# A change to a kernel

A Trainium2 kernel in raw Bass. Each change is traced through the code before it is run; then its result is given, and at the end why.

## The inputs

From the reference program:

~~~python
kernel_name = 'mk_recurrent_d1_jaxref_r8_1110f9'
~~~

The reference program's inputs, by name, type and shape:

~~~text
L0_attn_hidden_states: float32 [4, 512, 256]
L0_attn_qkv_w: float32 [3072, 256]
L0_attn_g_w: float32 [2048, 256]
L0_attn_b_w: float32 [16, 256]
L0_attn_gk_w: float32 [16, 256]
L0_attn_conv_w: float32 [3072, 4]
L0_attn_out_norm_w: float32 [128]
L0_attn_o_w: float32 [256, 2048]
L0_ffn_w1: float32 [704, 256]
L0_ffn_w2: float32 [704, 256]
L0_ffn_w3: float32 [256, 704]
~~~

## The kernel

This version passes the check below. Parts that the changes do not touch are left out, as marked.

~~~python
from contextlib import ExitStack
import concourse.bass as bass
from concourse import mybir
F32 = mybir.dt.float32
BF16 = mybir.dt.bfloat16
I32 = mybir.dt.int32
ALU = mybir.AluOpType
ACT = mybir.ActivationFunctionType
AX = mybir.AxisListType
P = 128
NB = 4
HG = 4
NC = 4
SEQ = NC * P
NG = 4
NI = NB * NG
D = 256
KD = D // P
F = 704
FM = 6
FR = F - (FM - 1) * P
NT = 2 * HG + 2
RSQRT_SEED = float(0x5F3759DF)
OUT_EPS = 1e-5
NEWTON = 3
C_ID, C_STR, C_ONES = 0, 128, 256
C_ALL = 384
C_HXA, C_HXB, C_IND, C_THREE, C_TRI = C_ALL, C_ALL + P, C_ALL + 2 * P, C_ALL + (2 + HG) * P, C_ALL + (3 + HG) * P
# ... lines 29 to 33 left out
class Count:
    def __init__(self, sem, per, step=1, start=0):
        self.sem, self.per, self.step, self.start = sem, per, step, start
    def after(self, n, k):
        return (n * self.per + k) * self.step + self.start
def wait(eng, count, n, k):
    v = count.after(n, k)
    if not isinstance(v, int) or v > count.start:
# ... lines 42 to 62 stand in the diff
    name = stage.rstrip("0123456789")
    j = int(stage[len(name):] or 0)
    if name[0] in "LR":
        return name, j, -1 if name[0] == "R" and j == NC - 1 else 0
    return name, j, -1 if name in BACK else 1
def ring():
    uses = []
    for stage in ORDER["pe"]:
        name, j, shift = parts_of(stage)
        if name in FREED:
            uses.append((stage, FREED[name][0], j if name == "QR" else j + 1, shift < 0))
        elif f"{name}{j}" in FREED:
# ... lines 75 to 79 left out
def bodies(eng, name_, stages, before={}, after={}, last={}):
    def body(k, parity):
        for stage in ORDER[name_]:
# ... lines 83 to 90 left out
            elif n == NI and stage in after:
                after[stage]()
    for k in range(-1, NI + 1):
        body(k, k % 2)
RSQRT_STEPS = 3 + 3 * NEWTON
def rsqrt_steps(dve, sem, done, x, h, y, t):
    dve.wait_ge(sem, done)
    dve.tensor_scalar(h, x, -0.5, None, ALU.mult).then_inc(sem, 1)
    dve.tensor_scalar(y.bitcast(I32), x.bitcast(I32), 1, None, ALU.arith_shift_right).then_inc(sem, 1)
    dve.wait_ge(sem, done + 2)
    dve.tensor_scalar(y.bitcast(I32), y.bitcast(I32), -1.0, RSQRT_SEED, ALU.mult, ALU.add).then_inc(sem, 1)
    for i in range(NEWTON):
        dve.wait_ge(sem, done + 3 + 3 * i)
        dve.tensor_tensor(t, y, y, ALU.mult).then_inc(sem, 1)
        dve.wait_ge(sem, done + 4 + 3 * i)
# ... lines 106 to 112 stand in the diff
            return ctx.enter_context(nc.sbuf_tensor(name, shape, dt))
        def two(name, cols, dt=F32):
            return [sb(f"{name}{j}", [P, cols], dt) for j in range(2)]
# ... lines 116 to 129 stand in the diff
        OB = sb("OB", [P, 4 * SEQ])
        wt = sb("wt", [P, 6, KD, P])
        wot = sb("wot", [P, HG, D])
        cwt = sb("cwt", [P, 6, 4])
        taps4 = sb("taps4", [P, 4 * SEQ])
        xr, cacc = ([taps4[:, (2 * a + j) * SEQ:(2 * a + j + 1) * SEQ] for j in range(2)] for a in range(2))
        th = two("th", SEQ)
        sqr = two("sqr", SEQ)
        VT = sb("VT", [P, SEQ])
        gr = sb("gr", [P, SEQ])
        gsb = VT
        X32, X64 = sb("X32", [P, SEQ]), sb("X64", [P, SEQ])
        RY = sb("RY", [P, SEQ])
        S, o2 = sb("S", [P, SEQ]), sb("o2", [P, SEQ])
        Kh, OT = two("Kh", SEQ), two("OT", SEQ)
        blkB, blkU, blkt = sb("blkB", [P, 32, 32]), sb("blkU", [P, 16, 32]), sb("blkt", [P, 144])
# ... lines 146 to 148 left out
        banks = [ctx.enter_context(nc.psum_tensor(f"bank{j}", [P, 512], F32)) for j in range(8)]
        bX, bZ, bO, bY, bS = banks[3:8]
        def sem(name):
            return ctx.enter_context(nc.semaphore(name))
        def heads(t, c=None):
            a = t[:, :] if c is None else t[:, c * SEQ:(c + 1) * SEQ]
            return a.rearrange("p (h t) -> p h t", h=HG)
# ... lines 156 to 158 left out
        def each(v, n=P):
            return v.unsqueeze(2).to_broadcast([P, v.shape[1], n])
        ident = cs[:, C_ID:C_ID + P]
        X = [QT[t // 8][:, (t % 8) * D:(t % 8 + 1) * D] for t in range(16)]
        bst, mv = SG[0][:, 0:96], SG[0][:, 128:160]
        zs, na, ez, spl = SG[0][:, 256:768], SG[0][:, 768:1280], SG[0][:, 1280:1792], SG[1][:, 0:512]
        gl, lb, Gs, Hs, Ws = (SG[1][:, 512 + 256 * j:768 + 256 * j] for j in range(5))
        rowf = BP[0][:, 0:512]
# ... lines 167 to 179 stand in the diff
                for j in range(4):
                    half = QT[j // 2][:, (j % 2) * 4 * D:(j % 2 + 1) * 4 * D]
                    sp.dma_start(half.rearrange("p (t d) -> p t d", d=D), xv[j]).then_inc(s_x[j], 16)
                sp.dma_start(cs[:, :], cst[:, 0:C_ALL]).then_inc(s_c, 16)
                sp.dma_start(c0, cst[:, C_ALL:C_END]).then_inc(s_c, 16)
                sp.dma_start(bgs, bgk).then_inc(s_bg, 16)
                sp.dma_start(wv[:, :], onw).then_inc(s_bg, 16)
                sp.wait_ge(s_bg, 32)
            @block.gpsimd
            def _(pool):
                for t in (T32, X32, X64, HX, GX):
                    pool.memset(t[:], 0.0).then_inc(s_init, 1)
                pool.memset(acc[:, :], 0.0).then_inc(s_init, 1)
                pool.memset(T64[:, :], 0.0).then_inc(s_init, 1)
                for t in U:
                    pool.memset(t[:, :], 0.0).then_inc(s_init, 1)
                pool.memset(nhalf[:, :], -0.5).then_inc(s_init, 1)
                pool.wait_ge(s_c, 32)
                pool.wait_ge(s_init, 10)
                for c in range(NC):
# ... lines 200 to 206 stand in the diff
                    if t % 4 == 0:
                        dve.wait_ge(s_x[t // 4], 16)
                    dve.bn_stats(bst[:, 6 * t:6 * t + 6], X[t]).then_inc(s_ln, 1)
                for t in range(16):
# ... lines 211 to 215 left out
                dve.tensor_scalar(tx, var, 1e-5, None, ALU.add).then_inc(s_ln, 1)
                rsqrt_steps(dve, s_ln, 33, tx, th_, ty, tt)
                for t in range(16):
                    if t == 0:
                        dve.wait_ge(s_ln, 33 + RSQRT_STEPS)
                    dve.tensor_scalar(X[t], X[t], mv[:, 2 * t:2 * t + 1], ty[:, t:t + 1],
                                      ALU.subtract, ALU.mult).then_inc(s_ln, 1)
# ... lines 223 to 227 left out
            def _(act):
# ... lines 229 to 232 left out
            def _(pe):
                pe.wait_ge(s_c, 32)
                for q in range(8):
                    kk, tq = q // 4, q % 4
                    pe.wait_ge(s_ln, 33 + RSQRT_STEPS + 4 * tq + 4)
                    for j in range(4):
                        mm = pe.transpose(banks[q][:, j * P:(j + 1) * P], X[4 * tq + j][:, kk * P:(kk + 1) * P], ident)
                    mm.then_inc(s_xt, 1)
        FP = FM * P
        raw = [U[0][:, 0:KD * F], wt[:].rearrange("p t k o -> p (t k o)")[:, 0:KD * F]]
# ... lines 243 to 249 left out
        def up(pe, b, m):
# ... lines 251 to 253 left out
            for w in range(2):
                for kk in range(KD):
                    for a in range(3):
                        mm = pe.matmul(banks[3 + 3 * w + m % 2][:, :], w12[w][:, kk, m * P:(m + 1) * P],
                                       parts[a][:, kk, bass.ds(b * SEQ, SEQ)],
                                       start=(kk == 0 and a == 0), stop=(kk == KD - 1 and a == 2))
            mm.then_inc(f_up, 1)
        def up_tanh(act, b, m):
            act.wait_ge(f_up, b * FM + m + 1)
            act.wait_ge(f_hid, b * FM + (m or 1))
            act.activation(th[m % 2][:, :], banks[3 + m % 2][:, :], ACT.Tanh, scale=0.5).then_inc(f_th, 1)
        def hidden(dve, b, m):
            dve.wait_ge(f_th, b * FM + m + 1)
            dve.wait_ge(f_dn, b * NC + 1)
# ... lines 268 to 280 stand in the diff
            eng.dma_start(wt[:, lo:hi], wa[n % NG, :, lo:hi]).then_inc(C[name].sem, 16)
        def gate_weights(eng, n):
            wait(eng, C["proj"], n, 6)
            eng.dma_start(wt[:, 2:6], wa[n % NG, :, 6:NT]).then_inc(C["wg"].sem, 16)
        def taps(eng, n):
            wait(eng, C["conv"], n - 1, 18)
# ... lines 287 to 293 stand in the diff
                eng.dma_start(HX[3:15, :, u, :], rows[256 + 16 * n:272 + 16 * n].rearrange("(c h) a t -> (h a) c t", h=HG)
                              ).then_inc(C["rowl"].sem, 16)
        def bank(name):
            return banks[RING_AT[name] % BANKS]
        def wait_bank(pe, name, n):
            j, m = RING_AT[name] - BANKS, n
            while True:
                if j < 0:
                    j, m = j + len(RING), m - 1
                    if isinstance(m, int) and m < 0:
                        return
                use = RING[j]
                here = use is not None
                if here and isinstance(m, int):
                    here = 2 <= m < NI + 2 if use[3] else m < NI
                if here:
                    wait(pe, C[use[1]], m - 2 if use[3] else m, use[2])
                    return
                j -= BANKS
        def split(pool, q):
            b, kk = q // KD, q % KD
            def go():
                if q == 0:
                    wait(pool, C["o"], NI - 2, 4)
                    wait(pool, C["proj"], NI - 1, NT)
                r = xnT[:, kk, b * SEQ:(b + 1) * SEQ]
                for j in range(3):
                    part = parts[j][:, kk, b * SEQ:(b + 1) * SEQ]
                    if j:
                        pool.wait_ge(f_lo, 5 * q + 2 * j)
                    pool.tensor_copy(part, r).then_inc(f_lo, 1)
                    if j < 2:
                        pool.wait_ge(f_lo, 5 * q + 2 * j + 1)
                        pool.tensor_tensor(r, r, part, ALU.subtract).then_inc(f_lo, 1)
            return go
        with nc.Block() as block:
            @block.tensor
            def _(pe):
                def project(n, p, t):
                    name = f"P{t}" if t < 6 else f"G{t - 6}"
                    if t in (0, 2, 6):
                        wait(pe, C[{0: "wkv", 2: "wq", 6: "wg"}[t]], n, 1)
                    wait_bank(pe, name, n)
                    for kk in range(KD):
                        mm = pe.matmul(bank(name)[:, :], wt[:, t if t < 6 else t - 4, kk, :], xnT[:, kk, bass.ds((n // NG) * SEQ, SEQ)],
                                       start=(kk == 0), stop=(kk == KD - 1))
                    mm.then_inc(C["proj"].sem, 1)
                def gram(n, p, _):
                    wait(pe, C["silu"], n, 1)
                    wait_bank(pe, "GR0", n)
                    for c in range(NC):
                        kc = KT[p][:, c * P:(c + 1) * P]
                        mm = pe.matmul(bank("GR0")[:, c * P:(c + 1) * P], kc, kc, start=True, stop=True)
                    mm.then_inc(C["grp"].sem, 1)
                def rows_of(src, ready, k, name, done):
                    def go(n, p, _):
                        wait(pe, C[ready], n, k)
                        wait_bank(pe, name, n)
                        t = src[p] if isinstance(src, list) else src
                        for c in range(NC):
# ... lines 354 to 366 stand in the diff
                    wait_bank(pe, f"E{c}", n)
                    def late(a):
                        return a.rearrange("p (h u t) -> p u h t", h=HG, u=2)
# ... lines 370 to 378 stand in the diff
                    pe.matmul(bank(f"QK{c}")[:, :], KT[p][:, c * P:(c + 1) * P], QT[p][:, c * SEQ:(c + 1) * SEQ],
                              start=True, stop=True).then_inc(C["qkp"].sem, 1)
                def out_t(n, p, c):
                    wait(pe, C["fs"], n, c + 1)
                    wait_bank(pe, f"OT{c}", n + 2)
                    for h in range(HG):
                        o = c * SEQ + h * P
                        mm = pe.transpose(bank(f"OT{c}")[:, h * P:(h + 1) * P], OB[:, o:o + P], ident)
                    mm.then_inc(C["otp"].sem, 1)
                def out_proj(n, p, c):
                    wait(pe, C["ot"], n, c + 1)
                    wait(pe, C["wol"], n, 1)
                    wait_bank(pe, f"OUT{c}", n + 2)
                    for h in range(HG):
                        mm = pe.matmul(bank(f"OUT{c}")[:, 0:D], OT[c % 2][:, h * P:(h + 1) * P], wot[:, h, :],
                                       start=(h == 0), stop=(h == HG - 1))
                    mm.then_inc(C["outp"].sem, 1)
# ... lines 396 to 399 left out
                def lc(n, p, c):
                    wait(pe, C["tt"], n, 2)
                    wait(pe, C["xe64"], n, c)
                    for j in range(8):
                        mm = pe.matmul(unit(bX, j, 64, 0, 64)[0:64], unit(BP[p], 8 * c + j, P, 64, P), unit(T32, 8 * c + j, 64, 0, 64),
                                       start=True, stop=True)
                    mm.then_inc(C["x32"].sem, 1)
                def ld(n, p, c):
                    wait(pe, C["xe32"], n, c + 1)
                    wait(pe, C["uf"], n, c)
                    for j in range(8):
                        mm = pe.matmul(unit(bZ, j, 64, 0, 64)[0:64], unit(X32, j, 64, 0, 64), odd_blocks(U[p], 8 * c + j), start=True, stop=True)
                    mm.then_inc(C["z32"].sem, 1)
                def le(n, p, c):
                    wait(pe, C["u64"], n, c + 1)
                    wait(pe, C["tt"], n, 4)
                    for j in range(8):
                        mm = pe.matmul(unit(bX, j, 64, 0, 64)[64:P], unit(BP[p], 8 * c + j, P, 32, 96), unit(T64, 8 * c + j, 64, 0, 64),
                                       start=True, stop=True)
                    mm.then_inc(C["x64"].sem, 1)
                def lf(n, p, c):
                    wait(pe, C["xe64"], n, c + 1)
                    for j in range(8):
                        mm = pe.matmul(unit(bZ, j, 64, 0, 64)[0:64], unit(X64, j, 64, 0, 64), unit(U[p], 8 * c + j, P, 64, P),
                                       start=True, stop=True)
                    mm.then_inc(C["z64"].sem, 1)
                def ra(n, p, c):
                    wait(pe, C["s"], n, c)
                    wait(pe, C["oe"], n, c)
                    if n == NI - 1 and c == 2:
                        wait(pe, C["uf"], n, 2)
                        pe.wait_ge(f_sum, 7)
                        ones = cs[:, C_ONES:C_ONES + P]
# ... lines 433 to 435 left out
                    pe.matmul(bO[:, :], KT[p][:, c * P:(c + 1) * P], S[:, :], start=True, stop=True).then_inc(C["ks"].sem, 1)
                def rb(n, p, c):
                    if c:
                        wait(pe, C["rr"], n, c)
                    else:
                        wait(pe, C["vn"], n, 1)
                    wait(pe, C["uf"], n, c // 2 + 1)
                    wait(pe, C["ye"], n, c)
                    for h in range(HG):
                        rhs = RY[:, h * P:(h + 1) * P] if c else Vn[p][:, 0:P]
# ... lines 446 to 451 stand in the diff
                        wait(pe, C["qt"], n, c)
                    else:
                        wait(pe, C["oe"], n, 0)
                    for h in range(HG):
                        if c:
                            pe.matmul(bO[:, h * P:(h + 1) * P], heads(QT[p], c)[:, h, :], S[:, h * P:(h + 1) * P],
                                      start=True, stop=False)
                        mm = pe.matmul(bO[:, h * P:(h + 1) * P], heads(PT[p], c)[:, h, :], RY[:, h * P:(h + 1) * P],
                                       start=(c == 0), stop=True)
                    mm.then_inc(C["o"].sem, 1)
                def rd(n, p, c):
# ... lines 463 to 466 left out
                    for h in range(HG):
                        mm = pe.matmul(bS[:, h * P:(h + 1) * P], Kh[c % 2][:, h * P:(h + 1) * P], RY[:, h * P:(h + 1) * P],
                                       start=True, stop=True)
                    mm.then_inc(C["su"].sem, 1)
                def scalars():
                    for t in range(16):
                        for kk in range(KD):
                            mm = pe.matmul(bX[:, 32 * t:32 * t + 32], xnT[:, kk, t * P:(t + 1) * P], bgs[:, kk, :],
                                           start=(kk == 0), stop=(kk == KD - 1))
                    mm.then_inc(s_z, 1)
                def cumsums():
                    pe.wait_ge(s_g, 8)
                    pe.matmul(bZ[:, 0:256], c0[:, C_TRI - C_ALL:C_TRI - C_ALL + P], gl, start=True, stop=True)
                    pe.matmul(bZ[:, 256:512], cs[:, C_ONES:C_ONES + P], gl, start=True, stop=True).then_inc(s_cum, 1)
                def transpose_rows():
                    pe.wait_ge(s_g, 10)
                    for q, src in enumerate((Gs, Gs, Hs, Hs)):
                        mm = pe.transpose(bO[:, q * P:(q + 1) * P], src[:, (q % 2) * P:(q % 2 + 1) * P], ident)
                    mm.then_inc(s_rt, 1)
# ... lines 486 to 488 left out
                    for m in ms:
                        up(pe, 0, m)
                pe.sem_inc(C["outp"].sem, 1)
                pe.sem_inc(f_dn, 1)
# ... lines 493 to 499 stand in the diff
                                 OUT1=lambda: first_ups(5)))
            @block.scalar
            def _(act):
                def conv_start(n, p, t):
                    if t == 0:
                        wait(act, C["cl"], n, 1)
                    wait(act, C["proj"], n, t + 1)
                    wait(act, C["silu"], n, t - 1)
                    act.copy(xr[t % 2][:, :], bank(f"P{t}")[:, :])
                    act.activation(cacc[t % 2][:, :], bank(f"P{t}")[:, :], ACT.Identity,
                                   scale=cwt[:, t, 3:4]).then_inc(C["raw"].sem, 1)
                    if t == 1 and n < NI - 1:
                        weights(act, n + 1, "wkv", 0, 2)
                    if t == 5:
                        gate_weights(act, n)
                def silu_tanh(n, p, t):
                    wait(act, C["conv"], n, 3 * t + 3)
                    wait(act, C["silu"], n, t - 1)
                    if t < 2:
                        wait(act, C["gate"], n - 1, HG)
                    act.activation(th[t % 2][:, :], cacc[t % 2][:, :], ACT.Tanh, scale=0.5).then_inc(C["th"].sem, 1)
                    if t == 5 and n < NI - 1:
                        taps(act, n + 1)
                def gate_tanh(n, p, h):
                    wait(act, C["proj"], n, 7 + h)
                    if h < 2:
                        wait(act, C["silu"], n, 6)
                    else:
                        wait(act, C["gate"], n, h - 1)
                    act.activation(th[h % 2][:, :], bank(f"G{h}")[:, :], ACT.Tanh, scale=0.5).then_inc(C["th"].sem, 1)
                    if h == 3 and n < NI - 1:
# ... lines 531 to 537 stand in the diff
                def v_rows(n, p, _):
                    wait(act, C["tvp"], n, 1)
                    wait(act, C["kn_"], n, 3)
                    wait(act, C["rr"], n - 2, 3)
                    for c in range(NC):
                        last = act.activation(Vn[p][:, c * P:(c + 1) * P], bank("TV0")[:, c * P:(c + 1) * P], ACT.Identity,
                                              scale=ik[p][:, c:c + 1])
                    last.then_inc(C["vn"].sem, 1)
                def decay(n, p, c):
                    wait(act, C["ep"], n, c + 1)
# ... lines 548 to 557 stand in the diff
                    wait(act, C["x32"], n, c + 1)
                    x, y = (t.rearrange("p (j m u) -> p j m u", j=8, m=2) for t in (bX[0:64, :], X32[:, :]))
                    act.mul(y[32:64, :, 0, :], x[32:64, :, 0, :], -1.0)
                    act.mul(y[96:128, :, 1, :], x[0:32, :, 1, :], -1.0).then_inc(C["xe32"].sem, 1)
# ... lines 562 to 568 left out
                def rb(n, p, c):
                    wait(act, C["y"], n, c + 1)
                    wait(act, C["o"], n, c)
                    act.activation(RY[:, :], bY[:, :], ACT.Identity, scale=rk[p][:, c:c + 1]).then_inc(C["ye"].sem, 1)
                def rc(n, p, c):
                    wait(act, C["o"], n, c + 1)
# ... lines 575 to 588 stand in the diff
                    act.activation(o2[:, :], OB[:, c * SEQ:(c + 1) * SEQ], ACT.Square).then_inc(C["o2"].sem, 1)
                def scale_out(n, p, c):
                    wait(act, C["nf"], n, 1)
                    for h in range(HG):
                        o = OB[:, c * SEQ + h * P:c * SEQ + (h + 1) * P]
                        last = act.activation(o, o, ACT.Identity, scale=fo[:, 4 * c + h:4 * c + h + 1])
                    last.then_inc(C["fs"].sem, 1)
                def softplus():
                    act.wait_ge(s_abs, 1)
                    act.activation(ez, na, ACT.Exp).then_inc(s_exp, 1)
                    act.wait_ge(s_exp, 1)
                    act.activation(ez, ez, ACT.Ln, bias=1.0).then_inc(s_log, 1)
                def decays():
                    act.wait_ge(s_cum, 1)
                    act.activation(eG[:, :], bZ[:, 0:256], ACT.Exp).then_inc(s_eg, 1)
                    act.activation(eGC[:, :], bZ[:, 256:512], ACT.Exp).then_inc(s_eg, 1)
                    act.wait_ge(s_w, 1)
# ... lines 606 to 611 stand in the diff
                    for m in ms:
                        up_tanh(act, 0, m)
# ... lines 614 to 620 stand in the diff
            def _(dve):
                def tap(d):
                    def conv(n, p, t):
                        if d == 1:
                            wait(dve, C["raw"], n, t + 1)
                        else:
                            wait(dve, C["conv"], n, 3 * t + d - 1)
                        a, b = cacc[t % 2], xr[t % 2]
                        dve.scalar_tensor_tensor(a[:, d:SEQ], b[:, 0:SEQ - d], cwt[:, t, 3 - d:4 - d], a[:, d:SEQ],
                                                 ALU.mult, ALU.add).then_inc(C["conv"].sem, 1)
                    return conv
                def silu(n, p, t):
                    wait(dve, C["th"], n, t + 1)
# ... lines 634 to 636 left out
                    elif t == 1:
                        wait(dve, C["tvp"], n - 1, 1)
# ... lines 639 to 643 left out
                    if t >= 2:
                        a, b = (v.rearrange("p (c t) -> p c t", c=NC) for v in (a, b))
                    dve.scalar_tensor_tensor(dst, a, 1.0, b, ALU.add, ALU.mult).then_inc(C["silu"].sem, 1)
                def gate(n, p, h):
                    wait(dve, C["th"], n, 7 + h)
                    wait(dve, C["ot"], n - 2, 4)
                    dve.scalar_tensor_tensor(SG[p][:, h * SEQ:(h + 1) * SEQ], th[h % 2][:, :], 1.0, bank(f"G{h}")[:, :],
                                             ALU.add, ALU.mult).then_inc(C["gate"].sem, 1)
                def stats_k(n, p, _):
                    wait(dve, C["sk"], n, 1)
                    wait(dve, C["ku"], n - 1, 2)
                    dve.tensor_reduce(kx[:, :], heads(sqr[1]), AX.X, ALU.add).then_inc(C["nk"].sem, 1)
                def gram_cols(n, p, _):
                    wait(dve, C["grp"], n, 1)
                    wait(dve, C["kn_"], n, 2)
                    wait(dve, C["qt"], n - 1, 3)
                    for c in range(NC):
# ... lines 661 to 670 stand in the diff
                    t = PT[p][:, c * SEQ:(c + 1) * SEQ]
                    dve.scalar_tensor_tensor(t, bank(f"QK{c}")[:, :], rk[p][:, c:c + 1], t,
                                             ALU.mult, ALU.mult).then_inc(C["pt"].sem, 1)
                def build_b(n, p, c):
                    wait(dve, C["e"], n, c + 1)
                    wait(dve, C["gr"], n, 1)
# ... lines 677 to 679 left out
                    b, pt = blocks(heads(BP[p], c)), blocks(heads(PT[p], c))
                    g = blocks(gr[:, c * P:(c + 1) * P].unsqueeze(1).to_broadcast([P, HG, P]))
                    dve.tensor_tensor(b[:, :, 0:4:3, :], pt[:, :, 0:2, :], g[:, :, 0:2, :], ALU.mult)
                    dve.tensor_tensor(b[:, :, 1:3, :], pt[:, :, 2:4, :], g[:, :, 2:4, :], ALU.mult).then_inc(C["bp"].sem, 1)
                def lt(n, p, _):
                    wait(dve, C["ur"], n, 8)
# ... lines 686 to 701 left out
                def ra(n, p, c):
                    wait(dve, C["ks"], n, c)
                    wait(dve, C["o"], n, c)
                    if n == NI - 1 and c == 2:
                        dve.tensor_scalar(thr, bZ[:, 0:3], 0.5 / (F * D), 0.5e-8, ALU.mult, ALU.add).then_inc(f_q, 1)
                        dve.tensor_scalar(nthr, bZ[:, 0:3], -0.5 / (F * D), -0.5e-8, ALU.mult, ALU.add).then_inc(f_q, 1)
                    wait(dve, C["vn"], n, 1)
                    wait(dve, C["ks_"], n, 2)
# ... lines 710 to 742 left out
                                             wv[:, 0:1], sg, ALU.mult, ALU.mult).then_inc(C["ot"].sem, 1)
# ... lines 744 to 746 left out
                    dve.tensor_tensor(a, bank(f"OUT{c}")[:, 0:D], a, ALU.add).then_inc(C["acc"].sem, 1)
# ... lines 748 to 763 left out
                def decays():
# ... lines 765 to 786 left out
                def abs_sums(*js):
                    def go():
# ... lines 789 to 792 left out
                        for j in js:
                            src = raw[j] if j < 2 else (KT[0], Kn[0])[j - 2][:, :] if j < 4 else w3[4]
                            dve.tensor_reduce(sums[:, j:j + 1], src, AX.X, ALU.add, apply_absolute_value=True).then_inc(f_sum, 1)
                        if js[-1] == 4:
                            dve.tensor_reduce(sums[0:FR, 5:6], w3[5][0:FR], AX.X, ALU.add, apply_absolute_value=True).then_inc(f_sum, 1)
# ... lines 798 to 818 left out
                ffn = dict(H2=abs_sums(0), H3=abs_sums(1), H4=abs_sums(2, 3), H5=abs_sums(4), QK2=pads, QK3=ternary(0))
# ... lines 820 to 825 left out
                bodies(dve, "dve", dict(
                    Ca=tap(1), Cb=tap(2), Cc=tap(3), H=silu, G=gate, SK=stats_k, GT=gram_cols, SQ=stats_q, QK=weigh,
                    BB=build_b, Lt=lt, Ld=ld, Ra=ra, Rd=rd, Rs=rs, FN=out_factor, OT=gated, OUT=add_out),
                       before=dict(Ca0=log_sigmoids, Cc0=decays, Ca1=row_splits), after=ffn,
                       last=dict(OT0=lambda: first_hiddens(0, 1), OT1=lambda: first_hiddens(2), OUT0=lambda: first_hiddens(3)))
                first_hiddens(4, 5)
            @block.gpsimd
            def _(pool):
# ... lines 834 to 840 stand in the diff
                    sub = C["sub"]
                    if j == 0:
                        wait(pool, C["dgr"], n, 1)
                        wait(pool, C["eye"], n, 1)
                    for s in range(*((0, 11), (11, 21), (21, STEPS))[j]):
                        r, w = s // 2 + 1, STEPS - s
                        t = blkt[:, 0:r * w].rearrange("p (r t) -> p r t", r=r)
                        col = blkU[:, 0:r, s:s + 1].to_broadcast([P, r, w])
                        row = blkB[:, s:s + 1, s + 1:32].to_broadcast([P, r, w])
                        wait(pool, sub, n, 2 * s)
                        pool.tensor_tensor(t, col, row, ALU.mult).then_inc(sub.sem, 1)
# ... lines 852 to 854 left out
                def norm_k(n, p, _):
                    wait(pool, C["nk"], n, 1)
# ... lines 857 to 859 left out
                    wait(pool, C["gr"], n - 2, 1)
                    pool.tensor_scalar(ku[:, :], kx[:, :], 4e-6, None, ALU.add).then_inc(C["ku"].sem, 1)
                    wait(pool, C["ku"], n, 1)
                    pool.tensor_tensor(rk[p][:, :], ku[:, :], nhalf[:, 0:NC], ALU.pow).then_inc(C["kn_"].sem, 1)
# ... lines 864 to 866 left out
                    wait(pool, C["kn_"], n, 1)
                    pool.tensor_tensor(rk2[p][:, :], rk[p][:, :], rk[p][:, :], ALU.mult).then_inc(C["kn_"].sem, 1)
                    pool.tensor_scalar(kq[:, :], kx[:, :], 4e-6, 0.5, ALU.add, ALU.mult).then_inc(C["ku"].sem, 1)
                    wait(pool, C["ku"], n, 2)
                    pool.tensor_tensor(ik[p][:, :], kq[:, :], rk[p][:, :], ALU.mult).then_inc(C["kn_"].sem, 1)
                    pool.tensor_tensor(by(wk[p][:, :]), by(wK[:, g]), r, ALU.mult).then_inc(C["ks_"].sem, 1)
                    pool.tensor_copy(dec[p][:, :], eGC[:, g]).then_inc(C["ks_"].sem, 1)
# ... lines 874 to 877 left out
                def k_scaled(n, p, c):
                    wait(pool, C["ks_"], n, 2)
                    wait(pool, C["kn"], n, 1)
                    wait(pool, C["su"], n, c - 1 if c else 0)
                    k = Kn[p][:, c * P:(c + 1) * P].unsqueeze(1).to_broadcast([P, HG, P])
                    pool.tensor_tensor(heads(Kh[c % 2]), k, each(wk[p][:, 4 * c:4 * c + 4]), ALU.mult).then_inc(C["kh"].sem, 1)
# ... lines 884 to 887 left out
            def _(sp):
                def out_weights(n):
                    wait(sp, C["outp"], n - 1, 4)
                    sp.dma_start(wot[:], wo[n % NG]).then_inc(C["wol"].sem, 16)
                def blocks_out(n, p):
                    wait(sp, C["bp"], n, 4)
                    for b in range(4):
                        src = BP[p][32 * b:32 * b + 32, :].rearrange("p (u t) -> p u t", t=P)[:, :, 32 * AT[b]:32 * AT[b] + 32]
                        dst = diag.rearrange("(b u) r t -> b r u t", b=4)[b]
                        sp.dma_start(dst, src).then_inc(C["dgw"].sem, 16)
                    wait(sp, C["sub"], n - 1, 2 * STEPS)
                    wait(sp, C["tuw"], n - 1, 1)
                    sp.dma_start(blkU[:], cst[:, C_EYE:C_EYE + SEQ].rearrange("p (r t) -> p r t", t=32)).then_inc(C["eye"].sem, 16)
                    wait(sp, C["dgw"], n, 4)
                    sp.dma_start(blkB[:], diag.rearrange("k r t -> k (r t)").unsqueeze(1).to_broadcast([64, 2, 1024])).then_inc(C["dgr"].sem, 16)
                def store_inverses(n):
                    wait(sp, C["sub"], n, 2 * STEPS)
                    wait(sp, C["ur"], n - 1, 8)
                    sp.dma_start(tri_d, blkU[:]).then_inc(C["tuw"].sem, 16)
                    wait(sp, C["tuw"], n, 1)
                def place_inverses(n, p):
                    wait(sp, C["y"], n - 2, 4)
                    wait(sp, C["tt"], n - 2, 4)
                    for b in range(4):
                        for q in range(2):
                            dst = U[p][32 * b + q:32 * b + 32:2, :].rearrange("p (u t) -> p u t", t=P)[:, :, 32 * b:32 * b + 32]
                            src = tri_d.rearrange("(b u q) r t -> b q r u t", b=4, q=2)[b, q]
                            sp.dma_start(dst, src).then_inc(C["ur"].sem, 16)
                weights(sp, 0, "wkv", 0, 2)
# ... lines 917 to 926 stand in the diff
                    if n >= 2:
                        out_weights(n - 1)
                    store_inverses(n)
                    place_inverses(n, n % 2)
                wait(sp, C["o"], NI - 2, 4)
                wait(sp, C["y"], NI - 2, 4)
                wait(sp, C["tt"], NI - 2, 4)
                wait(sp, C["kh"], NI - 2, 3)
                wait(sp, C["proj"], NI - 1, NT)
                sp.dma_start(raw[0].rearrange("p (k f) -> p k f", k=KD), w1t.rearrange("(k p) f -> p k f", k=KD)).then_inc(f_w, 16)
                sp.dma_start(raw[1].rearrange("p (k f) -> p k f", k=KD), w2t.rearrange("(k p) f -> p k f", k=KD)).then_inc(f_w, 16)
                for m in range(FM):
                    r = FR if m == FM - 1 else P
                    sp.dma_start(w3[m][0:r], w3t[m * P:m * P + r]).then_inc(f_w, 16)
                out_weights(NI - 1)
# ... lines 942 to 944 left out
        with nc.Block() as block:
            f_tg, f_ug, f_xin, f_fin, f_st = (sem(x) for x in ("down_tanh", "gated_steps", "x_reloaded", "final_ready", "stored"))
            @block.sync
            def _(sp):
# ... lines 949 to 956 left out
                sp.wait_ge(f_st, 16 * NB * NC + 16)
            @block.gpsimd
            def _(pool):
# ... lines 960 to 962 left out
            def _(dve):
                for x1 in (f_ug, f_fin):
                    dve.sem_inc(x1, 1)
                def gated(b):
                    for c in range(NC):
                        t = b * NC + c
                        dve.wait_ge(f_tg, t + 1)
                        dve.scalar_tensor_tensor(ug[c % 2], tg[c % 2], 1.0, banks[c % 2][:, 0:D], ALU.add, ALU.mult).then_inc(f_ug, 1)
                        dve.wait_ge(f_ug, 2 * t + 2)
                        dve.scalar_tensor_tensor(ug[c % 2], ug[c % 2], 0.25, acc[:, bass.ds(t * D, D)], ALU.mult, ALU.mult).then_inc(f_ug, 1)
# ... lines 973 to 982 left out
            def _(act):
# ... lines 984 to 995 left out
            def _(pe):
                def down(b):
                    for c in range(NC):
                        t = b * NC + c
                        pe.wait_ge(f_ug, 2 * t + 1 if c == 0 else 2 * t - 1)
                        for m in range(FM):
                            if c == 0:
                                pe.wait_ge(f_hid, b * FM + m + 2)
                            mm = pe.matmul(banks[c % 2][:, 0:D], hid[m][:, c * P:(c + 1) * P], w3[m],
# ... lines 1005 to 1029 left out
def kernel(**inputs):
# ... lines 1031 to 1036 left out
    tap = a["attn_conv_w"].reshape(6 * HG, P, 4)
    gw = a["attn_g_w"].reshape(4 * HG, P, D)
    order = [[16 + g, 20 + g] + [4 * g + h for h in range(HG)] for g in range(NG)]
    tiles = np.stack([np.concatenate([qkv[order[g]], gw[4 * g:4 * g + 4]]) for g in range(NG)])
    arrays = {
        "x": a["attn_hidden_states"].reshape(NI * P, D),
        "wa": tiles.reshape(NG, NT, P, KD, P).transpose(0, 4, 1, 3, 2),
        "cw": np.stack([tap[order[g]] for g in range(NG)]).transpose(0, 2, 1, 3),
        "bgk": np.concatenate([a["attn_gk_w"], a["attn_b_w"]]).reshape(32, KD, P).transpose(2, 1, 0),
        "wo": a["attn_o_w"].reshape(D, NG, HG, P).transpose(1, 3, 2, 0),
        "onw": a["attn_out_norm_w"].reshape(P, 1),
        "w1t": a["ffn_w1"].T, "w2t": a["ffn_w2"].T, "w3t": a["ffn_w3"].T,
        "cst": constants(),
    }
    arrays = {f"in_{k}": np.ascontiguousarray(v) for k, v in arrays.items()}
# ... lines 1052 to 1057 stand in the diff
    attention_kernel(nc, out=out, **args)
    r = run_bass_kernel_spmd(nc, [arrays], core_ids=[0])
    return r.results[0]["out"].reshape(NB, SEQ, D)
~~~

## The check

Each version is built for the chip and then run in the instruction-level simulator with its race detector on. The run must end, and the outputs must be finite and agree with the reference within bounds. A version can fail by a data race, a semaphore race, a deadlock, NaN or inf, wrong values, a read of memory that it has not written, or a refusal by the build. The simulator fills memory that was never written with NaN and refuses most reads of bytes that still belong to an earlier tile.

## Change 1, to the kernel above

~~~diff
--- before.py
+++ after.py
@@ -42,21 +42,20 @@
         eng.wait_ge(count.sem, v)
 ORDER = dict(
     pe="""
-        P0 Ra3 P1 Rb3 P2 TK Rc3 P3 Lc0 GR E0 Ld0 E1 E2 E3 TV Le0 P4 Lf0 Lc1 OT0 P5 Rb0 Ld1 Rd0 Rc0
-        Le1 OT1 OUT0 Ra1 QR1 OT2 Lf1 Rb1 OUT1 Rd1 Rc1 G0 OT3 OUT2 G1 QK0 G2 SQ0 SQ1 Ra2 QK1 SQ2 SQ3
-        QK2 OUT3 Rb2 QK3 QR2 Rc2 G3 Rd2 QR3""".split(),
+        P0 Ra3 P1 Rb3 P2 TK Rc3 P3 Lc0 GR E0 Ld0 E1 E2 E3 TV Le0 P4 Lf0 Lc1 OT0 P5 Rb0 Ld1 Rd0 Rc0 Le1 OT1 OUT0 Ra1
+        OT2 Lf1 Rb1 OUT1 Rd1 Rc1 G0 OT3 OUT2 G1 QK0 G2 SQ0 SQ1 Ra2 OUT3 QK1 SQ2 SQ3 QK2 Rb2 QK3 Rc2 G3 Rd2""".split(),
     act="""
-        P0 P1 H0 Rb3 TK H1 P2 Rc3 Ro3 Lc0 P3 E0 E1 E2 E3 TV Le0 FS0 Lf0 Lc1 H2 FS1 Rb0 P4 H3 Rc0 FS2
-        P5 Le1 Ro0 QR1 H4 Rb1 FS3 H5 G0 G1 Rc1 SQ0 SQ1 Lf1 G2 SQ2 Ro1 SQ3 Rb2 Rc2 Ro2 QR2 G3 QR3""".split(),
+        P0 P1 H0 Rb3 TK H1 P2 Rc3 Ro3 Lc0 P3 E0 E1 E2 E3 TV Le0 FS0 Lf0 Lc1 H2 FS1 Rb0 P4 H3 Rc0 FS2 P5 Le1 Ro0 QR1 H4
+        Rb1 FS3 H5 G0 G1 Rc1 SQ0 SQ1 Lf1 G2 SQ2 Ro1 SQ3 Rb2 Rc2 Ro2 QR2 G3 QR3""".split(),
     dve="""
-        Ra3 Ca0 Cb0 Cc0 Ca1 H0 Cb1 Cc1 SK Lt H1 Rs3 GT Ld0 FN BB0 BB1 BB2 BB3 Ca2 Cb2 Cc2 Ca3 Cb3 H2
-        Cc3 Ld1 OT0 H3 Ca4 Rd0 OT1 Cb4 Ra1 OUT0 Cc4 Ca5 Cb5 Cc5 H4 OT2 H5 OUT1 Rd1 OT3 G0 OUT2 Rs0
-        G1 QK0 G2 Ra2 SQ3 Rs1 QK1 QK2 QK3 OUT3 Rd2 Rs2 G3""".split(),
+        Ra3 Ca0 Cb0 Cc0 Ca1 H0 Cb1 Cc1 SK Lt H1 Rs3 GT Ld0 FN BB0 BB1 BB2 BB3 Ca2 Cb2 Cc2 Ca3 Cb3 H2 Cc3 Ld1 OT0 H3
+        Ca4 Rd0 OT1 Cb4 Ra1 OUT0 Cc4 Ca5 Cb5 Cc5 H4 OT2 H5 OUT1 Rd1 OT3 G0 OUT2 Rs0 G1 QK0 SQ0 SQ1 G2 Ra2 Rs1 QK1 SQ2
+        SQ3 QK2 QK3 OUT3 Rd2 Rs2 G3""".split(),
     pool="""
         Rk0 SK FN Rk1 Rk2 IV0 IV1 IV2 QR1 QR2 QR3""".split())
 BACK = ("FN", "FS", "OT", "OUT")
 FREED = {"P": ("raw", 6), "GR0": ("gr", 1), "TV0": ("vn", 1), "TK0": ("kn", 1),
-         "E": ("e", 4), "OT": ("ot", 4), "OUT": ("acc", 4), "SQ0": ("nq", 1), "QK": ("pt", 4), "QR": ("eq", 3),
+         "E": ("e", 4), "OT": ("ot", 4), "OUT": ("acc", 4), "SQ": ("sq", 4), "QK": ("pt", 4),
          "G": ("gate", 4)}
 BANKS = 3
 def parts_of(stage):
@@ -106,7 +105,7 @@
         dve.tensor_tensor(t, t, h, ALU.mult).then_inc(sem, 1)
         dve.wait_ge(sem, done + 5 + 3 * i)
         dve.scalar_tensor_tensor(y, t, 1.5, y, ALU.add, ALU.mult).then_inc(sem, 1)
-def attention_kernel(nc, x, wa, cw, bgk, wo, onw, w1t, w2t, w3t, cst, rows, diag, tri_d, out):
+def attention_kernel(nc, x, wa, cw, bgk, wo, onw, w1t, w2t, w3t, cst, rows, erow, diag, tri_d, out):
     ctx = ExitStack()
     with ctx:
         def sb(name, shape, dt=F32):
@@ -116,14 +115,13 @@
         xnT = sb("xnT", [P, KD, NB * SEQ])
         acc = sb("acc", [P, NB * NC * D])
         cs = sb("cs", [P, C_ALL])
-        one3 = sb("one3", [P, P], BF16)
         HX = sb("HX", [P, NC, 2, P], BF16)
         GX = sb("GX", [P, NC, HG * P], BF16)
         eG, eGC, wK = sb("eG", [P, NI * 16]), sb("eGC", [P, NI * 16]), sb("wK", [P, NI * 16])
         wv = sb("wv", [P, 1])
         KT, Kn, Vn = two("KT", SEQ), two("Kn", SEQ), two("Vn", SEQ)
         QT, SG, BP, PT = two("QT", 4 * SEQ), two("SG", 4 * SEQ), two("BP", 4 * SEQ), two("PT", 4 * SEQ)
-        rk, eq2, so = two("rk", NC), two("eq2", 16), two("so", 16)
+        rk, eq2, so, qn = two("rk", NC), two("eq2", 16), two("so", 16), two("qn", 16)
         wk, dec, rk2, ik = two("wk", 16), two("dec", 16), two("rk2", NC), two("ik", NC)
         ku, kq = sb("ku", [P, NC]), sb("kq", [P, NC])
         T32, T64, U = sb("T32", [P, 2 * SEQ]), sb("T64", [P, 2 * SEQ]), two("U", 4 * SEQ)
@@ -167,13 +165,14 @@
         rest = BP[0][:, 512:1024]
         rowp = BP[1][:, 0:768].bitcast(BF16).rearrange("p (q a t) -> p q a t", q=4, a=3)
         c0 = PT[0][:, 0:C_END - C_ALL]
+        eR = BP[1][:, 1280:1536]
         bgs = BP[1][:, 1024:1088].rearrange("p (k o) -> p k o", k=KD)
         with nc.Block() as block:
             s_x, s_c, s_bg, s_rows = [sem(f"x_loaded{j}") for j in range(4)], sem("constants_loaded"), sem("bgk_loaded"), sem("rows_stored")
             s_init, s_ln, s_xt, s_xte = sem("constants_cast"), sem("layernorm_steps"), sem("x_transposed"), sem("xT_copied")
             s_z, s_zc, s_abs, s_exp, s_log = sem("z_ready"), sem("z_steps"), sem("abs_ready"), sem("exp_ready"), sem("log_ready")
             s_cum, s_g, s_w, s_rt, s_split = sem("cumsum_ready"), sem("G_steps"), sem("weights_ready"), sem("rows_transposed"), sem("split_steps")
-            s_eg = sem("decays_ready")
+            s_eg, s_er = sem("decays_ready"), sem("decay_rows_ready")
             @block.sync
             def _(sp):
                 xv = x.rearrange("(n t p) d -> n p t d", p=P, n=4)
@@ -200,7 +199,6 @@
                     pool.tensor_copy(GX[:, c, :], c0[:, C_IND - C_ALL:C_IND - C_ALL + 512]).then_inc(s_init, 1)
                     pool.tensor_copy(HX[:, c], c0[:, C_HXA - C_ALL:C_HXA - C_ALL + 2 * P].rearrange("p (u t) -> p u t", u=2)
                                      ).then_inc(s_init, 1)
-                pool.tensor_copy(one3[:, :], c0[:, C_THREE - C_ALL:C_THREE - C_ALL + P]).then_inc(s_init, 1)
             @block.vector
             def _(dve):
                 for t in range(16):
@@ -268,13 +266,13 @@
             dve.scalar_tensor_tensor(hid[m], th[m % 2][:, :], 1.0, banks[6 + m % 2][:, :],
                                      ALU.add, ALU.mult).then_inc(f_hid, 1)
         C = {name: Count(sem(name), per) for name, per in dict(
-            proj=NT, raw=6, conv=18, th=6 + HG, silu=6, sq=4, sk=1, sqp=4, nk=1, kn_=3, ks_=2, nq=1,
-            ku=2, tkp=1, kn=1, tvp=1, vn=1, grp=1, gr=1, ep=4, e=4, bp=4, qkp=4, pt=4, qrp=3, eq=3, qt=3,
+            proj=NT, raw=6, conv=18, th=6 + HG, silu=6, sq=4, sk=1, sqp=4, qs=4, nk=1, kn_=3, ks_=2, nq=1,
+            ku=2, tkp=1, kn=1, tvp=1, vn=1, grp=1, gr=1, ep=4, e=4, bp=4, qkp=4, pt=4, qt=3,
             gate=4, sub=2 * STEPS, tt=4, x32=2, xe32=2, z32=2, u64=2, x64=2, xe64=2, z64=2, uf=2,
             ks=3, rr=3, y=4, ye=4, o=4, oe=4, su=3, s=3, kh=3, o2=4, sr=4, fx=1, nf=1, fs=4, otp=4, ot=4,
             outp=4, acc=4).items()}
         C["outp"].start = 1
-        for name, per in dict(wkv=1, wq=1, wg=1, cl=1, wol=1, rowl=3, dgw=4, dgr=1, eye=1, tuw=1, ur=8).items():
+        for name, per in dict(eq=3, wkv=1, wq=1, wg=1, cl=1, wol=1, rowl=3, dgw=4, dgr=1, eye=1, tuw=1, ur=8).items():
             C[name] = Count(sem(name + "_dma"), per, 16)
         def weights(eng, n, name, lo, hi):
             wait(eng, C["proj"], n - 1, 2 if lo == 0 else NT)
@@ -287,7 +285,6 @@
             eng.dma_start(cwt[:], cw[n % NG]).then_inc(C["cl"].sem, 16)
         def row_parts(eng, n):
             wait(eng, C["ep"], n - 1, 4)
-            wait(eng, C["qrp"], n - 1, 3)
             eng.dma_start(GX[0:3].rearrange("p c (h t) -> p (c h) t", h=HG),
                           rows[16 * n:16 * n + 16].rearrange("r a t -> a r t")).then_inc(C["rowl"].sem, 16)
             for u in range(2):
@@ -354,13 +351,12 @@
                             mm = pe.transpose(bank(name)[:, c * P:(c + 1) * P], t[:, c * P:(c + 1) * P], ident)
                         mm.then_inc(C[done].sem, 1)
                     return go
-                def stats_q(n, p, c):
-                    wait(pe, C["sq"], n, 1 + c)
-                    if c == 0:
-                        wait_bank(pe, "SQ0", n)
+                def q_rows(n, p, c):
+                    wait(pe, C["silu"], n, 6)
+                    wait_bank(pe, f"SQ{c}", n)
                     for h in range(HG):
-                        mm = pe.matmul(bank("SQ0")[:, 4 * c + h:4 * c + h + 1], sqr[c % 2][:, h * P:(h + 1) * P],
-                                       cs[:, C_ONES:C_ONES + 1], start=True, stop=True)
+                        o = c * SEQ + h * P
+                        mm = pe.transpose(bank(f"SQ{c}")[:, h * P:(h + 1) * P], QT[p][:, o:o + P], ident)
                     mm.then_inc(C["sqp"].sem, 1)
                 def exponent(n, p, c):
                     wait(pe, C["rowl"], n, 3)
@@ -370,9 +366,6 @@
                     for u in range(2):
                         mm = pe.matmul(late(bank(f"E{c}")[:, :])[:, u], HX[:, c, u, :], late(GX[:, c, :])[:, u], start=True, stop=True)
                     mm.then_inc(C["ep"].sem, 1)
-                def row_g(n, p, c):
-                    wait_bank(pe, f"QR{c}", n)
-                    pe.matmul(bank(f"QR{c}")[:, :], one3[:, :], GX[:, c, :], start=True, stop=True).then_inc(C["qrp"].sem, 1)
                 def qk(n, p, c):
                     wait(pe, C["silu"], n, 6)
                     wait_bank(pe, f"QK{c}", n)
@@ -446,6 +439,8 @@
                         mm = pe.matmul(bY[:, h * P:(h + 1) * P], heads(U[p], c)[:, h, :], rhs, start=True, stop=True)
                     mm.then_inc(C["y"].sem, 1)
                 def rc(n, p, c):
+                    if n == 0 and c == 0:
+                        pe.wait_ge(s_er, 1)
                     wait(pe, C["ye"], n, c + 1)
                     wait(pe, C["pt"], n, c + 1)
                     if c:
@@ -493,7 +488,7 @@
                 bodies(pe, "pe", dict(
                     P=project, G=lambda n, p, t: project(n, p, t + 6), GR=gram,
                     TK=rows_of(KT, "silu", 1, "TK0", "tkp"), TV=rows_of(VT, "silu", 2, "TV0", "tvp"),
-                    SQ=stats_q, E=exponent, QR=row_g, QK=qk, OT=out_t, OUT=out_proj,
+                    SQ=q_rows, E=exponent, QK=qk, OT=out_t, OUT=out_proj,
                     Lc=lc, Ld=ld, Le=le, Lf=lf, Ra=ra, Rb=rb, Rc=rc, Rd=rd),
                        before=dict(P0=scalars, P2=cumsums, TK=transpose_rows),
                        last=dict(OT0=lambda: first_ups(0, 1, 2), OT1=lambda: first_ups(3), OUT0=lambda: first_ups(4),
@@ -531,7 +526,7 @@
                         weights(act, n + 1, "wq", 2, 6)
                 def k_rows(n, p, _):
                     wait(act, C["tkp"], n, 1)
-                    wait(act, C["sqp"], n - 1, 4)
+                    wait(act, C["qs"], n - 1, 4)
                     act.activation(sqr[1][:, :], bank("TK0")[:, :], ACT.Square).then_inc(C["sk"].sem, 1)
                     wait(act, C["kh"], n - 2, 3)
                     act.copy(Kn[p][:, :], bank("TK0")[:, :]).then_inc(C["kn"].sem, 1)
@@ -548,10 +543,11 @@
                     wait(act, C["o"], n - 2, c + 1)
                     act.activation(PT[p][:, c * SEQ:(c + 1) * SEQ], bank(f"E{c}")[:, :], ACT.Exp).then_inc(C["e"].sem, 1)
                 def row_decay(n, p, c):
-                    wait(act, C["qrp"], n, c)
                     wait(act, C["bp"], n, 4)
                     wait(act, C["qt"], n, c - 1)
-                    act.activation(gr[:, :], bank(f"QR{c}")[:, :], ACT.Exp).then_inc(C["eq"].sem, 1)
+                    r = 16 * n + 4 * c
+                    act.dma_start(gr[:, :], erow[r:r + 4].rearrange("h t -> (h t)").unsqueeze(0).to_broadcast([P, SEQ])
+                                  ).then_inc(C["eq"].sem, 16)
                     if c == 3 and n < NI - 1:
                         row_parts(act, n + 1)
                 def lc(n, p, c):
@@ -575,14 +571,11 @@
                     wait(act, C["otp"], n - 1, c + 1)
                     act.copy(OB[:, c * SEQ:(c + 1) * SEQ], bO[:, :]).then_inc(C["oe"].sem, 1)
                 def square_q(n, p, c):
-                    wait(act, C["silu"], n, 6)
+                    wait(act, C["sqp"], n, c + 1)
+                    wait(act, C["qs"], n if c > 1 else n - 1, c - 1 if c > 1 else c + 3)
                     if c == 1:
                         wait(act, C["nk"], n, 1)
-                    elif c == 0:
-                        wait(act, C["sqp"], n - 1, 3)
-                    else:
-                        wait(act, C["sqp"], n, c - 1)
-                    act.activation(sqr[c % 2][:, :], QT[p][:, c * SEQ:(c + 1) * SEQ], ACT.Square).then_inc(C["sq"].sem, 1)
+                    act.activation(sqr[c % 2][:, :], bank(f"SQ{c}")[:, :], ACT.Square).then_inc(C["sq"].sem, 1)
                 def square_o(n, p, c):
                     wait(act, C["oe"], n, c + 1)
                     wait(act, C["sr"], n, c)
@@ -606,6 +599,9 @@
                     act.activation(wK[:, :], Ws, ACT.Exp).then_inc(s_eg, 1)
                     act.wait_ge(s_eg, 1)
                     act.mul(eG[:, :], eG[:, :], -1.0).then_inc(s_eg, 1)
+                def decay_rows():
+                    act.wait_ge(s_rt, 1)
+                    act.activation(eR, bO[:, 0:256], ACT.Exp).then_inc(s_er, 1)
                 def first_tanhs(*ms):
                     if ms[0] == 0:
                         wait(act, C["gate"], NI - 1, HG)
@@ -614,7 +610,7 @@
                 bodies(act, "act", dict(
                     P=conv_start, H=silu_tanh, G=gate_tanh, TK=k_rows, TV=v_rows, E=decay,
                     SQ=square_q, QR=row_decay, Lc=lc, Le=le, Lf=lf, Rb=rb, Rc=rc, Ro=square_o, FS=scale_out),
-                       before=dict(P0=softplus, H0=decays),
+                       before=dict(P0=softplus, H0=decays, TK=decay_rows),
                        last=dict(FS0=lambda: first_tanhs(0, 1), FS2=lambda: first_tanhs(2), FS3=lambda: first_tanhs(3)))
                 first_tanhs(4, 5)
             @block.vector
@@ -661,10 +657,13 @@
                         last = dve.scalar_tensor_tensor(gr[:, c * P:(c + 1) * P], bank("GR0")[:, c * P:(c + 1) * P],
                                                         rk2[p][:, c:c + 1], cs[:, C_STR:C_STR + P], ALU.mult, ALU.mult)
                     last.then_inc(C["gr"].sem, 1)
-                def stats_q(n, p, _):
-                    wait(dve, C["sqp"], n, 4)
-                    dve.tensor_scalar(eq2[p][:, :], bank("SQ0")[:, 0:16], OUT_EPS * P, OUT_EPS * P * 4e-6,
-                                      ALU.mult, ALU.add).then_inc(C["nq"].sem, 1)
+                def stats_q(n, p, c):
+                    wait(dve, C["sq"], n, c + 1)
+                    dve.tensor_reduce(qn[p][:, 4 * c:4 * c + 4], heads(sqr[c % 2]), AX.X, ALU.add).then_inc(C["qs"].sem, 1)
+                    if c == 3:
+                        wait(dve, C["qs"], n, 4)
+                        dve.tensor_scalar(eq2[p][:, :], qn[p][:, :], OUT_EPS * P, OUT_EPS * P * 4e-6,
+                                          ALU.mult, ALU.add).then_inc(C["nq"].sem, 1)
                 def weigh(n, p, c):
                     wait(dve, C["qkp"], n, c + 1)
                     wait(dve, C["bp"], n, c + 1)
@@ -834,7 +833,7 @@
                 def q_decay(n, p, c):
                     wait(pool, C["eq"], n, c)
                     wait(pool, C["qkp"], n, c + 1)
-                    wait(pool, C["sq"], n, c + 1)
+                    wait(pool, C["sqp"], n, c + 1)
                     q = QT[p][:, c * SEQ:(c + 1) * SEQ]
                     pool.tensor_tensor(q, q, gr[:, :], ALU.mult).then_inc(C["qt"].sem, 1)
                 def invert_blocks(n, p, j):
@@ -917,10 +916,13 @@
                 taps(sp, 0)
                 weights(sp, 0, "wq", 2, 6)
                 out_weights(0)
+                sp.wait_ge(s_er, 1)
+                for q in range(2):
+                    sp.dma_start(erow[q * P:(q + 1) * P], eR[:, q * P:(q + 1) * P]).then_inc(s_rows, 16)
                 for q in range(4):
                     sp.wait_ge(s_split, 5)
                     sp.dma_start(rows[q * P:(q + 1) * P], rowp[:, q]).then_inc(s_rows, 16)
-                sp.wait_ge(s_rows, 64)
+                sp.wait_ge(s_rows, 96)
                 row_parts(sp, 0)
                 for n in range(NI):
                     blocks_out(n, n % 2)
@@ -1052,6 +1054,7 @@
     nc = bacc.Bacc("TRN2", target_bir_lowering=False, num_devices=1)
     args = {k[3:]: nc.dram_tensor(k, v.shape, mb.dt.from_np(v.dtype), kind="ExternalInput").ap() for k, v in arrays.items()}
     args["rows"] = nc.dram_tensor("rows", (4 * P, 3, P), BF16, kind="Internal").ap()
+    args["erow"] = nc.dram_tensor("erow", (NI * 16, P), F32, kind="Internal").ap()
     args["diag"] = nc.dram_tensor("diag", (64, 32, 32), F32, kind="Internal").ap()
     args["tri_d"] = nc.dram_tensor("tri_d", (P, 16, 32), F32, kind="Internal").ap()
     out = nc.dram_tensor("out", (NI * P, D), F32, kind="ExternalOutput").ap()
~~~

### Trace

1. The diff, hunk by hunk.
 - `ORDER`, `FREED`: PE loses QR1-3 and moves OUT3 ahead of QK1. DVE gains SQ0, SQ1, SQ2. SQ0-3 each take a ring bank, freed by `sq`.
 - Signature, buffers: `erow` (DRAM 256x128 F32) added, `one3` dropped, `qn` added; `eR = BP[1][:, 1280:1536]`; semaphore `s_er`.
 - `one3` copy removed from pool.
 - Counts: `qs=4` in, `qrp` out, `eq` now a DMA count of 3x16.
 - `row_parts` loses its `qrp` wait.
 - PE `stats_q` becomes `q_rows` (transposes); `row_g` goes; `rc` waits `s_er`.
 - ACT: `k_rows` waits `qs`; `row_decay` becomes a DMA into `gr`; `square_q` reads PSUM; `decay_rows` is new.
 - DVE `stats_q` reduces per c. Pool `q_decay` waits `sqp`.
 - SP stores `eR`; `s_rows` target 96. `erow` is declared.

2. Body indices. `parts_of` gives shift 1 for BACK stages' opposite sense: BACK and R3 return -1, other L/R return 0, the rest return 1. In body k, SQ, QK and G run for n = k+1 and OT/OUT for n = k-1. So in the body where SQ handles n, OUT handles n-2. This agrees with `wait(pe, C[use[1]], m - 2 if use[3] else m, use[2])`.

3. Are the erow rows right? `transpose_rows` puts Gs columns 0-127 in `bO[:, 0:128]` and 128-255 in `bO[:, 128:256]`, partition = column. `erow[q*P:(q+1)*P]` receives `eR[:, q*P:(q+1)*P]`, so row r is Gs column r. The old path loaded `rows[16 * n:16 * n + 16]` as (c h), giving 16n+4c+h; the new one uses `r = 16 * n + 4 * c` and four rows, 512 values onto `gr`'s 512 columns. The layout agrees.

4. Is erow stored before it is read? SP waits `s_er` 1, issues two stores and four row stores on `s_rows`, and waits 96 = 6x16, the full total. Then it issues `row_parts(sp, 0)`; `rowl` leads to PE `ep`, ACT `e`, DVE `bp`, and `row_decay` waits `bp` 4. The chain is ordered, and it also covers later reuse of BP[1] at n=1. The read of `eR` closes through this same 96.

5. Can the prologue block on `s_er`? ACT `decay_rows` precedes TK and waits `s_rt`. PE issues `transpose_rows` before its own TK, after P2, whose "wq" load SP issues before `sp.wait_ge(s_er, 1)`. Nothing PE needs to reach TK comes from ACT after H0. No cycle is visible there. The first write of bO after it is Rc0 at n=0, covered by `pe.wait_ge(s_er, 1)`. DVE's `row_splits` lies in omitted lines. The Trainium skill's PSUM page counts ACT and DVE reads of one bank × quadrant as a collision, so a simultaneous read of bO is possible but not shown.

6. Is `gr` safe under DMA? QR1 waits `bp` 4, so `build_b` has finished with `gr`. QR2 waits `qt` 1 and QR3 `qt` 2; pool waits `eq` (n, c), the whole multiple of 16. No two of these DMAs overlap on the semaphore. `gram_cols` waits `qt` (n-1, 3).

7. Is `sqr` safe? SQ0 waits `qs` (n-1, 3), SQ1 (n-1, 4), SQ2 (n, 1), SQ3 (n, 2). `sqr[1]` is also used by TK: `k_rows` waits `qs` (n-1, 4) and SQ1 waits `nk`. DVE writes `qn` four times and waits `qs` (n, 4) before reading. After transposition the partition is t, so reducing over each head's columns gives per-token norms. `q_decay` overwrites QT only after `sqp` (n, c+1) and `qkp`.

8. Ring positions in the new PE order, stages in FREED only: P0 0, P1 1, P2 2, TK 3, P3 4, GR 5, E0 6, E1 7, E2 8, E3 9, TV 10, P4 11, OT0 12, P5 13, OT1 14, OUT0 15, OT2 16, OUT1 17, G0 18, OT3 19, OUT2 20, G1 21, QK0 22, G2 23, SQ0 24, SQ1 25, OUT3 26, QK1 27, SQ2 28, SQ3 29, QK2 30, QK3 31, G3 32. The total is 33, a multiple of BANKS = 3, so padding is not needed. The old order gave 33 too. The end of `ring` is omitted, but `bank` uses `RING_AT[name] % BANKS` and `wait_bank` steps back by 3.

9. Does DVE free each bank before it needs a later result? Tail of its order: `G1 QK0 SQ0 SQ1 G2 Ra2 Rs1 QK1 SQ2 SQ3 QK2 QK3 OUT3 Rd2 Rs2 G3`.
 - SQ0 (24) needs G1 (21), `gate` 2: DVE G1 comes before SQ0.
 - SQ1 (25) needs QK0 (22), `pt` 1: QK0 comes before SQ1.
 - OUT3 (26) needs G2 (23), `gate` 3: DVE G2 needs only PE G2, already issued.
 - QK1 (27) needs SQ0 and SQ2 (28) needs SQ1, freed by ACT's `sq`.
 - SQ3 (29) needs OUT3 (26), freed by `acc` 4. DVE places OUT3 after SQ3, so this one has to be followed.

10. Run n = 2, body k = 1. PE `q_rows(2, 0, 3)` calls `wait_bank(pe, "SQ3", 2)`: j = 26, m = 2, `RING[26]` is OUT3 with use[3] true. `here = 2 <= 2 < NI + 2` holds, so PE waits `acc` (0, 4) = 0*4+4 = 4. Fourth increment: DVE `add_out` for OUT3, n = 0, also in body 1.
 DVE reaches that OUT3 only after its SQ3, which does `wait(dve, C["sq"], n, c + 1)` with n=2, c=3: 2*4+4 = 12. ACT supplies the 12th only in SQ3, after `wait(act, C["sqp"], n, c + 1)`, also 12. PE's 12th `sqp` is the `mm.then_inc` of the very SQ3 that waits on `acc` 4. `acc` stands at 3 (OUT0, OUT1, OUT2 of n=0). PE waits for DVE, DVE for ACT, ACT for PE: a closed cycle.

11. Could the first bodies hit it sooner, or another event break it? For n = 0 and 1, `here` is false for OUT3; j falls to 23, G2, whose gate 3 DVE completes before SQ3. So bodies -1 and 0 go through. In body 1 nothing else increments `acc` among the printed lines, and each engine runs its list in order. In the old order the slot three after OUT3 was G3, and DVE had OUT3 before G3, so no such cycle existed.

12. Weighing. The wait cycle PE SQ3, ACT SQ3, DVE SQ3, DVE OUT3 holds on every schedule from n = 2. The possible ACT/DVE overlap on bO in the prologue would come earlier but depends on omitted lines. The erow, `gr`, `sqr` and `qn` hand-offs close. The forecast is a deadlock.

Verdict before the run: it deadlocks (chance of passing: 4 in 100).

### Result

The version failed with a data race.

~~~text
PsumBankConflict: PSUM bank conflict (core 0): Activation READ(bank5) and the earlier DVE READ(bank5) both use PSUM bank 5, partitions 0-31, and nothing orders them: the earlier instruction is DVE instruction #85 and engine Activation is only synchronized with DVE instructions through #84.
Prior Instruction I-8636 : DVE TensorCopy wait:S[rows_transposed]>=1 out=[dt.bfloat16@BP1_set:[[4096, 128], [384, 4], [1, 128]]] in=[dt.float32@bank5_set:[[512, 128], [1, 512]]]  update:S[split_steps]++1
Current Instruction I-5670 : ACT Activation wait:S[rows_transposed]>=1 out=[dt.float32@BP1_set+1280:[[2048, 128], [1, 256]]] in=[dt.float32@bank5_set:[[512, 128], [1, 256]], 0, 1, 0] func=ActivationFunctionType.Exp  update:S[decay_rows_ready]++1
~~~

## Trying a fix

Step 5 raised this overlap only as possible. ACT instruction I-5670, the `Exp` in `decay_rows`, reads bank5 (`bO`); DVE `TensorCopy` I-8636, instruction #85, reads the same bank. Both wait only for `rows_transposed` >= 1, and ACT is synchronized with DVE through #84. The added `act.activation(eR, bO[:, 0:256], ACT.Exp)` set it off. The copy belongs likely to left-out `row_splits`, whose later steps may read `bO` too. SP stores `rowp` after `split_steps` 5, so ACT must wait for 5, not 1; this needs no edit of left-out lines. Steps 9 and 10 separately found the `OUT3`/`SQ3` cycle: PE `SQ3` needs `acc` 4, while DVE adds `OUT3` after its own `SQ3`. Placing DVE `OUT3` before `SQ3` breaks it and keeps the new PE order.

~~~diff
--- before.py
+++ after.py
@@ -51,5 +51,5 @@
         Ra3 Ca0 Cb0 Cc0 Ca1 H0 Cb1 Cc1 SK Lt H1 Rs3 GT Ld0 FN BB0 BB1 BB2 BB3 Ca2 Cb2 Cc2 Ca3 Cb3 H2 Cc3 Ld1 OT0 H3
         Ca4 Rd0 OT1 Cb4 Ra1 OUT0 Cc4 Ca5 Cb5 Cc5 H4 OT2 H5 OUT1 Rd1 OT3 G0 OUT2 Rs0 G1 QK0 SQ0 SQ1 G2 Ra2 Rs1 QK1 SQ2
-        SQ3 QK2 QK3 OUT3 Rd2 Rs2 G3""".split(),
+        OUT3 SQ3 QK2 QK3 Rd2 Rs2 G3""".split(),
     pool="""
         Rk0 SK FN Rk1 Rk2 IV0 IV1 IV2 QR1 QR2 QR3""".split())
@@ -602,4 +602,5 @@
                 def decay_rows():
                     act.wait_ge(s_rt, 1)
+                    act.wait_ge(s_split, 5)
                     act.activation(eR, bO[:, 0:256], ACT.Exp).then_inc(s_er, 1)
                 def first_tanhs(*ms):
~~~

ACT reads `bO` only after all five split steps. DVE reaches them before `Ca1`, needing ACT only up to `H0`, so the wait before `TK` should close no cycle. DVE `OUT3` needs PE `OUT3`, which precedes PE `QK1`, already required by DVE `QK1`; `acc` 4 then precedes DVE `SQ3`. The remaining risk is in left-out lines: the split count, or an old `sqp` wait protecting `sqr`, `QT` or `BP[1]`. A pass is likelier than not. Chance of passing: 77 in 100.

The patched version passed the check.

The run confirms that the bank 5 conflict is gone and that both hunks together pass; neither was tested alone, and the patched version was not run on a chip. The race is cured, with more order than may be needed. "ACT must wait for 5" is too strong: only steps that read `bO` need the order. That later steps read it, and "all five", are guesses at left-out lines. Overlap of the Exp with the remaining steps is given up.

## Why change 1 failed

The rule that decides the case stands on the Trainium skill's PSUM page: two engines in one bank × quadrant need an order between them, even when both only read. One increment that releases both readers gives none, and disjoint outputs do not help. Before the change ACT had no read of `bO` at this point of the prologue, so likely DVE alone read the transposed rows.

A chip is at risk too: that page measured ScalarE-read with VectorE-read collisions as error 1004 when the two streams overlap, with the colliding readers mostly getting wrong data. Wrong data could enter `erow` through ACT's read, or BP1's bf16 row parts through DVE's.

The trace in hindsight. Step 5 found the place and dropped it: "a simultaneous read of bO is possible but not shown". Printed lines point to the reader. `transpose_rows` already signalled `s_rt`, so `bO` had a consumer before the change. GpSimd cannot read PSUM, and ACT's old `before` held only `softplus` and `decays`. That leaves DVE, whose `before` holds `row_splits`, likely the source of `rowp`. The new ACT wait names only `s_rt`, so it sets no order with DVE's read of `bO`. Step 12 then ranked this below a hang that needs body 1, although the prologue comes first.

Step 2's opening clause is garbled: BACK and R3 return -1, other L/R stages 0, the rest 1. Step 9's "DVE G2 needs only PE G2" is too short: DVE G2 also waits for ACT's G2 tanh (`th`) and for `ot`, and DVE must first pass SQ0 and SQ1. For these PE has issued its part before OUT3, so the claim that OUT3 gets its bank stands.

The cycle of steps 9 to 11 recounts correctly, but no run showed it, since the race stopped the first one. The patched version does not have it: DVE now runs OUT3 between SQ2 and SQ3, and the PE OUT3 it waits for comes before PE QK1.

To carry over. When a change adds a reader of a PSUM bank behind the producer's semaphore, find the accesses that other engines make to the same bank and quadrants, and require an order, either way round, between each of them and the new read; waiting for the same producer gives none between two readers.
